# Graph network with one mean layer and three edge-attention layers

A Trainium2 kernel in raw Bass, and a series of changes to it. Each change is traced through the code, then its result is given.

The kernel normalises node features and runs one edge pass with mean aggregation and three with softmax attention, each over tables that it first builds in DRAM. Each pass walks blocks of 1024 dst-ordered edges in windows of 64 nodes; a one-hot matrix `O` maps edges to window rows, and the PE transposes, expands and aggregates through it. Attention keeps a running maximum per node in `Mm`, carries it over block edges through `cr` and `cmat`, and rescales the first window column of `acc` by `pFac`. The loop is software-pipelined into stages A and B over three-slot buffers, with sync loading, GpSimd gathering, and VectorE, ScalarE and PE computing. Every V, P and A entry adds 1 to its `prog` semaphore, and `after` waits for the count that a named entry of a given step reaches.

## The inputs

The reference program's inputs, by name, type and shape:

~~~text
x: float32 [6250, 64]
src: int32 [206250]
dst: int32 [206250]
edge_attr_16: float32 [206250, 16]
edge_attr_32: float32 [206250, 32]
L0_gnn_W1: float32 [80, 64]
L0_gnn_b1: float32 [64]
L0_gnn_Wres: float32 [64, 64]
L0_gnn_bres: float32 [64]
L1_gnn_Wq0: float32 [64, 64]
L1_gnn_bq0: float32 [64]
L1_gnn_Wk0: float32 [64, 64]
L1_gnn_bk0: float32 [64]
L1_gnn_Wv0: float32 [64, 64]
L1_gnn_bv0: float32 [64]
L1_gnn_We0: float32 [32, 64]
L1_gnn_Ws0: float32 [64, 64]
L1_gnn_bs0: float32 [64]
L1_gnn_Wq1: float32 [64, 64]
L1_gnn_bq1: float32 [64]
L1_gnn_Wk1: float32 [64, 64]
L1_gnn_bk1: float32 [64]
L1_gnn_Wv1: float32 [64, 64]
L1_gnn_bv1: float32 [64]
L1_gnn_We1: float32 [32, 64]
L1_gnn_Ws1: float32 [64, 64]
L1_gnn_bs1: float32 [64]
L1_gnn_Wq2: float32 [64, 64]
L1_gnn_bq2: float32 [64]
L1_gnn_Wk2: float32 [64, 64]
L1_gnn_bk2: float32 [64]
L1_gnn_Wv2: float32 [64, 64]
L1_gnn_bv2: float32 [64]
L1_gnn_We2: float32 [32, 64]
L1_gnn_Ws2: float32 [64, 64]
L1_gnn_bs2: float32 [64]
L1_gnn_prelu_a: float32 []
~~~

## The kernel

This version passes the check below.

~~~python
import numpy as np
from contextlib import ExitStack
import concourse.bass as bass
from concourse import mybir
F32 = mybir.dt.float32
I32 = mybir.dt.int32
ALU = mybir.AluOpType
ACT = mybir.ActivationFunctionType
AX = mybir.AxisListType
BIG = 1.0e30
EPS = 1e-5
T = 8
BE = 128 * T
W = 64
class Sizes:
    def __init__(self, n, e):
        self.n = n
        self.e = e
        self.blocks = -(-e // BE)
        self.blocks += self.blocks % 2
        self.tiles = -(-(n + 1 + W) // 128)
        self.nc = self.tiles * 128
        self.idle = n + 1
        self.smax = W + self.blocks + -(-(n + 1) // W) + 3
        assert self.idle + W <= self.nc and self.smax <= 512
class At:
    def __init__(self, i, c):
        self.i, self.c = i, c
    def __add__(self, d):
        return At(self.i, self.c + d)
    def __sub__(self, d):
        return At(self.i, self.c - d)
    @property
    def slot(self):
        return self.c % 3
    def times(self, k, add):
        return self.i * k + (self.c // 3 * k + add)
    def value(self):
        return self.i * 3 + self.c
def gnn_program(nc, z, a):
    ctx = ExitStack()
    with ctx:
        build(nc, z, a, ctx)
def build(nc, z, a, ctx):
    B, NCOL, NT, SM = z.blocks, z.nc, z.tiles, z.smax
    N = z.n
    def sb(name, shape, dt=F32):
        return ctx.enter_context(nc.sbuf_tensor(name, shape, dt))
    def pb(name, shape, dt=F32):
        return ctx.enter_context(nc.psum_tensor(name, shape, dt))
    def sem(name):
        return ctx.enter_context(nc.semaphore(name))
    XR = sb("XR", [128, NT, 64])
    WK = sb("WK", [128, NT, 64])
    hT = sb("hT", [65, NCOL])
    acc = sb("acc", [128, NCOL])
    st = sb("st", [128, 4, NT])
    w1 = sb("w1", [65, 64])
    wr = sb("wr", [65, 64])
    bd16 = sb("bd16", [128, T * 64])
    wkvq = sb("wkvq", [65, 3, 192])
    bd32 = sb("bd32", [128, 3, 256])
    wskip = sb("wskip", [65, 3, 64])
    pra = sb("pra", [64, 1])
    ident = sb("ident", [128, 128])
    cmat = sb("cmat", [128, W])
    e0 = sb("e0", [64, 1])
    ioi = sb("ioi", [128, SM], I32)
    iof = sb("iof", [128, SM])
    bf = sb("bf", [128, SM])
    tbl = sb("tbl", [128, 2, SM], I32)
    ntr = sb("ntr", [128, 1], I32)
    fl = sb("fl", [1, 2, B], I32)
    flf = sb("flf", [1, 2, B])
    wi = sb("wi", [1, 2, B], I32)
    pe_ = sb("pe_", [1, 4, B + 1])
    pcol = sb("pcol", [128, 2, 2])
    cmp_ = sb("cmp_", [128, 2, SM])
    dlh = sb("dlh", [128, 2, 128])
    ones = sb("ones", [128, 128])
    n3 = sb("n3", [1, 2, SM])
    fbuf = sb("fbuf", [64, 2, 512])
    stg = sb("stg", [128, 2, 4, 192])
    G = [sb(f"G{u}", [128, T, 128]) for u in range(3)]
    sdn = [sb(f"sdn{u}", [128, 3 * T], I32) for u in range(3)]
    ea = [sb(f"ea{u}", [128, 256]) for u in range(3)]
    dr = [sb(f"dr{u}", [16, 128], I32) for u in range(3)]
    qw = [sb(f"qw{u}", [W, 64]) for u in range(3)]
    O = [sb(f"O{u}", [128, T, W]) for u in range(3)]
    OTs = [sb(f"OTs{u}", [W, T, 128]) for u in range(3)]
    kj = sb("kj", [128, T, 64])
    vj = [sb(f"vj{u}", [128, T, 64]) for u in range(3)]
    vals = [sb(f"vals{u}", [128, T, 128]) for u in range(3)]
    al = [sb(f"al{u}", [128, 2 * T]) for u in range(3)]
    tb = [sb(f"tb{u}", [16, 128]) for u in range(3)]
    flg = sb("flg", [16, 128])
    Fs = sb("Fs", [16, 128])
    fw = [sb(f"fw{u}", [128, T, 4]) for u in range(3)]
    cont = [sb(f"cont{u}", [128, 1]) for u in range(3)]
    cr = sb("cr", [128, 4])
    pbm = sb("pbm", [W, T + 1])
    X = sb("X", [W, 2, T + 1])
    Mm = sb("Mm", [W, 4])
    df = sb("df", [W, 2])
    fb = sb("fb", [W, 128])
    dd = sb("dd", [128, T, 2])
    pE = [pb(f"pE{u}", [128, T * 64]) for u in range(3)]
    pOT = pb("pOT", [W, T * 128])
    pQ = pb("pQ", [128, 512])
    pY = pOT[:, 0:512]
    pS = pb("pS", [128, 512])
    pG = pb("pG", [128, 512])
    pAT = pS[0:16, 0:128]
    pFb = pS[:, 128:144]
    pMn = pS[0:W, 160:160 + 4 * (T + 1)]
    pMe = pS[:, 200:200 + 4 * T]
    pFac = pG[:, 64:65]
    def dram(name, shape):
        return nc.dram_tensor(name, shape, F32, kind="Internal").ap()
    PT = dram("PT", [NCOL, 64])
    KV = [dram(f"KV{l}", [NCOL, 128]) for l in range(3)]
    QT = [dram(f"QT{l}", [NCOL, 64]) for l in range(3)]
    queue = {k: [] for k in "VAPGS"}
    done = {k: sem(f"done_{k}") for k in "VAPG"}
    count = dict.fromkeys("VAPG", 0)
    def op(k, f, *waits):
        count[k] += 1
        def run(e):
            for s, v in waits:
                e.wait_ge(s, v)
            f(e).then_inc(done[k], 1)
        queue[k].append(run)
        return done[k], count[k]
    def dma(k, s, n, f, *waits):
        def run(e):
            for q, v in waits:
                e.wait_ge(q, v)
            f(e).then_inc(s, 16)
        queue[k].append(run)
        return s, n
    def last(k):
        return done[k], count[k]
    s_w = sem("s_w")
    nw = [0]
    def load(out, src, k="S"):
        nw[0] += 16
        dma(k, s_w, nw[0], lambda e, out=out, src=src: e.dma_start(out, src))
    def row(v, m):
        return v.rearrange("(a m) -> a m", a=1) if m else v
    s_x = sem("s_x")
    s_fl = sem("s_fl")
    x_t = dma("S", s_x, 16, lambda e: e.dma_start(XR[:, :, :], a["x"].rearrange("(t p) c -> p t c", p=128)))
    dma("A", s_fl, 16, lambda e: e.dma_start(fl[:, 0, :], a["dst_first"]))
    fl_t = dma("A", s_fl, 32, lambda e: e.dma_start(fl[:, 1, :], a["dst_last"]))
    zb = op("V", lambda e: e.memset(bd16[:, :], 0.0))
    zb2 = op("V", lambda e: e.memset(bd32[:, :, :], 0.0))
    queue["S"].append(lambda e: e.wait_ge(*zb2))
    load(w1[0:64, :], a["W1"][0:64, :])
    load(w1[64:65, :], row(a["b1"], 1))
    load(wr[0:64, :], a["Wres"])
    load(wr[64:65, :], row(a["bres"], 1))
    for j in range(T):
        load(bd16[16 * j:16 * j + 16, 64 * j:64 * j + 64], a["W1"][64:80, :])
    for l in range(3):
        for m, c in enumerate("kvq"):
            load(wkvq[0:64, l, 64 * m:64 * m + 64], a[f"W{c}{l}"])
            load(wkvq[64:65, l, 64 * m:64 * m + 64], row(a[f"b{c}{l}"], 1))
        for j in range(4):
            load(bd32[32 * j:32 * j + 32, l, 64 * j:64 * j + 64], a[f"We{l}"])
        load(wskip[0:64, l, :], a[f"Ws{l}"])
        load(wskip[64:65, l, :], row(a[f"bs{l}"], 1))
    load(pra[:, :], a["prelu"].rearrange("(a m) -> a m", a=1).to_broadcast([64, 1]))
    w_t = (s_w, nw[0])
    op("G", lambda e: e.memset(ident[:, :], 0.0))
    op("G", lambda e: e.memset(cmat[:, :], 0.0))
    op("G", lambda e: e.memset(e0[:, :], 0.0))
    g0 = op("G", lambda e: e.memset(ones[:, :], 1.0))
    op("G", lambda e: e.affine_select(out=ident[:, :], in_=ident[:, :], compare_op=ALU.not_equal, fill=1.0,
                                      base=0, pattern=[[-1, 128]], channel_multiplier=1), g0)
    op("G", lambda e: e.affine_select(out=cmat[:, :], in_=cmat[:, :], compare_op=ALU.not_equal, fill=1.0,
                                      base=-127, pattern=[[W, W]], channel_multiplier=1))
    op("G", lambda e: e.affine_select(out=e0[:, :], in_=e0[:, :], compare_op=ALU.not_equal, fill=1.0,
                                      base=0, pattern=[[1, 1]], channel_multiplier=1))
    op("G", lambda e: e.iota(ioi[:, :], pattern=[[1, SM]], base=0, channel_multiplier=0))
    g_t = last("G")
    io_t = op("V", lambda e: e.tensor_copy(iof[:, :], ioi[:, :]), g_t)
    op("V", lambda e: e.tensor_copy(flf[:, :, :], fl[:, :, :]), fl_t)
    v = op("V", lambda e: e.tensor_tensor(wi[:, 0, :], fl[:, 1, :], fl[:, 0, :], ALU.subtract))
    v = op("V", lambda e: e.tensor_scalar(wi[:, 1, :], wi[:, 0, :], 6, None, ALU.arith_shift_right), v)
    v = op("V", lambda e: e.memset(pe_[:, :, :], 0.0), v)
    v = op("V", lambda e: e.memset(pe_[:, 3, :], 1.0), v)
    v = op("V", lambda e: e.tensor_copy(pe_[:, 0, 0:B], wi[:, 1, :]), v)
    v = op("V", lambda e: e.tensor_scalar(pe_[:, 0, 0:B], pe_[:, 0, 0:B], 1.0, None, ALU.add), v)
    v = op("V", lambda e: e.tensor_tensor_scan(pe_[:, 1, 1:B + 1], pe_[:, 3, 0:B], pe_[:, 0, 0:B], 0.0,
                                               ALU.mult, ALU.add), v)
    v = op("V", lambda e: e.scalar_tensor_tensor(pe_[:, 2, 0:B], pe_[:, 1, 0:B], -float(W), flf[:, 0, :],
                                                 ALU.mult, ALU.add), v)
    v = op("V", lambda e: e.tensor_tensor(pe_[:, 0, 0:B - 1], pe_[:, 2, 1:B], pe_[:, 2, 0:B - 1], ALU.subtract), v)
    v = op("V", lambda e: e.memset(pe_[:, 0, B - 1:B], 0.0), v)
    HB = B // 2
    for k in range(2):
        op("P", lambda e, k=k: e.matmul(pQ[0:HB, k:k + 1], pe_[:, 1, 1 + k:B + 1:2], ones[0:1, 0:1],
                                        start=True, stop=True), v, g_t)
        op("P", lambda e, k=k: e.matmul(pQ[0:HB, 2 + k:3 + k], pe_[:, 0, k:B:2], ones[0:1, 0:1],
                                        start=True, stop=True))
    p = op("P", lambda e: e.matmul(pQ[:, 4:5], ones[0:1, :], flf[:, 0, 0:1], start=True, stop=True))
    v = op("V", lambda e: e.tensor_copy(pcol[0:HB, :, :], pQ[0:HB, 0:4].rearrange("p (a b) -> p a b", a=2)), p)
    f0 = sb("f0", [128, 1])
    op("V", lambda e: e.tensor_copy(f0[:, :], pQ[:, 4:5]))
    for k in range(2):
        op("V", lambda e, k=k: e.tensor_scalar(cmp_[0:HB, k, :], iof[0:HB, :], pcol[0:HB, 0, k:k + 1], None,
                                               ALU.is_ge), v)
        v2 = op("V", lambda e, k=k: e.tensor_scalar(dlh[0:HB, k, :], ones[0:HB, :], pcol[0:HB, 1, k:k + 1], None,
                                                    ALU.mult))
    for k in range(2):
        op("P", lambda e, k=k: e.matmul(pS[:, 0:SM], ones[0:HB, :], cmp_[0:HB, k, :],
                                        start=k == 0, stop=k == 1), v2)
    for k in range(2):
        p = op("P", lambda e, k=k: e.matmul(pG[:, 0:SM], dlh[0:HB, k, :], cmp_[0:HB, k, :],
                                            start=k == 0, stop=k == 1))
    idle = float(z.idle)
    v = op("V", lambda e: e.scalar_tensor_tensor(bf[:, :], iof[:, :], float(W), pG[:, 0:SM], ALU.mult, ALU.add), p)
    v = op("V", lambda e: e.tensor_scalar(bf[:, :], bf[:, :], f0[:, 0:1], idle, ALU.add, ALU.min), v)
    v3 = op("V", lambda e: e.tensor_scalar(cmp_[:, 0, :], pS[:, 0:SM], float(B), idle, ALU.is_ge, ALU.mult), v)
    v = op("V", lambda e: e.tensor_tensor(bf[:, :], bf[:, :], cmp_[:, 0, :], ALU.max), v3)
    op("V", lambda e: e.tensor_copy(tbl[:, 1, :], bf[:, :]), v)
    op("V", lambda e: e.tensor_scalar(tbl[:, 0, :], pS[:, 0:SM], float(B - 1), None, ALU.min))
    v = op("V", lambda e: e.tensor_scalar(n3[:, 0, :], iof[0:1, :], 3.0, 2.0, ALU.mult, ALU.add))
    v = op("V", lambda e: e.tensor_scalar(n3[:, 0, :], n3[:, 0, :], pe_[:, 1, B:B + 1], None, ALU.is_le), v)
    v = op("V", lambda e: e.tensor_reduce(n3[:, 1, 0:1], n3[:, 0, :], AX.X, ALU.add), v)
    t_t = op("V", lambda e: e.tensor_copy(ntr[0:1, :], n3[:, 1, 0:1]), v)
    op("V", lambda e: e.memset(hT[64:65, :], 1.0))
    op("V", lambda e: e.memset(pMe, 0.0))
    op("V", lambda e: e.memset(flg[:, :], 0.0))
    op("V", lambda e: e.memset(acc[:, :], 0.0))
    for u in range(3):
        op("V", lambda e, u=u: e.memset(vals[u][:, :, 64:128], 1.0))
    def norm_rows(xt):
        bank = [pQ, pY]
        v = op("V", lambda e: e.tensor_reduce(st[:, 0, :], XR[:, :, :], AX.X, ALU.add), xt)
        v = op("V", lambda e: e.tensor_scalar(st[:, 0, :], st[:, 0, :], 1.0 / 64, None, ALU.mult), v)
        v = op("V", lambda e: e.tensor_tensor(WK[:, :, :], XR[:, :, :], st[:, 0, :].unsqueeze(2).to_broadcast(
            [128, NT, 64]), ALU.subtract), v)
        sq = acc[:, 0:NT * 64].rearrange("p (t c) -> p t c", c=64)
        v = op("V", lambda e: e.tensor_tensor(sq, WK[:, :, :], WK[:, :, :], ALU.mult), v)
        v = op("V", lambda e: e.tensor_reduce(st[:, 1, :], sq, AX.X, ALU.add), v)
        v = op("V", lambda e: e.tensor_scalar(st[:, 1, :], st[:, 1, :], 1.0 / 64, EPS, ALU.mult, ALU.add), v)
        s = op("A", lambda e: e.activation(st[:, 2, :], st[:, 1, :], ACT.Sqrt), v)
        v = op("V", lambda e: e.reciprocal(st[:, 3, :], st[:, 2, :]), s)
        v = op("V", lambda e: e.tensor_tensor(WK[:, :, :], WK[:, :, :], st[:, 3, :].unsqueeze(2).to_broadcast(
            [128, NT, 64]), ALU.mult), v)
        op("V", lambda e: e.memset(acc[:, 0:NT * 64], 0.0))
        evs = []
        for c in range(-(-NT // 4)):
            m = min(4, NT - 4 * c)
            for j in range(m):
                w = [v, g_t] if c < 2 else [evs[c - 2]]
                pt = op("P", lambda e, c=c, j=j: e.transpose(bank[c % 2][0:64, 128 * j:128 * j + 128],
                                                             WK[:, 4 * c + j, :], ident[:, :]), *w)
            evs.append(op("A", lambda e, c=c, m=m: e.activation(
                hT[0:64, 512 * c:512 * c + 128 * m], bank[c % 2][0:64, 0:128 * m], ACT.Relu), pt))
        return evs
    s_t = [sem(f"s_t{l}") for l in range(2)]
    nt = [0, 0]
    def tables(evs, lhs_n, weights, outs):
        bank = [pE[0], pE[1]]
        free = []
        for c in range(-(-NT // 2)):
            m = min(2, NT - 2 * c)
            g = (c // 2) % 2
            for j in range(m):
                w = [evs[c // 2]] + ([free[c - 2]] if c >= 2 else [w_t])
                pt = op("P", lambda e, c=c, j=j: e.matmul(
                    bank[c % 2][:, lhs_n * j:lhs_n * j + lhs_n], hT[:, 256 * c + 128 * j:256 * c + 128 * j + 128],
                    weights, start=True, stop=True), *w)
            w = [pt] + ([(s_t[g], nt[g])] if c % 2 == 0 and nt[g] else [])
            ev = op("A", lambda e, c=c, m=m, g=g: e.activation(
                stg[:, g, 2 * (c % 2):2 * (c % 2) + m, 0:lhs_n],
                bank[c % 2][:, 0:lhs_n * m].rearrange("p (t c) -> p t c", t=m), ACT.Copy), *w)
            free.append(ev)
            if c % 2 == 1 or 2 * c + m >= NT:
                t0, tn = 4 * (c // 2), min(4, NT - 4 * (c // 2))
                for tab, c0, cn in outs:
                    nt[g] += 16
                    dma("S", s_t[g], nt[g], lambda e, tab=tab, t0=t0, tn=tn, g=g, c0=c0, cn=cn: e.dma_start(
                        tab[128 * t0:128 * (t0 + tn), :].rearrange("(t p) c -> p t c", p=128),
                        stg[:, g, 0:tn, c0:c0 + cn]), ev)
        return [(s_t[0], nt[0]), (s_t[1], nt[1])]
    def fold(kind, l, vt):
        bank = [pQ, pY]
        evs = []
        lhs = wr[:, :] if kind == "mean" else wskip[:, l, :]
        for c in range(-(-NCOL // 512)):
            n = min(512, NCOL - 512 * c)
            sl = slice(512 * c, 512 * c + n)
            wc = slice(0, n)
            buf = fbuf[:, 0, 0:n]
            buf2 = fbuf[:, 1, 0:n]
            w = [w_t, vt] if c < 2 else [evs[c - 2]]
            pt = op("P", lambda e, c=c, sl=sl, n=n: e.matmul(bank[c % 2][0:64, 0:n], lhs, hT[:, sl],
                                                             start=True, stop=True), *w)
            v = last("V")
            if kind == "mean":
                v = op("V", lambda e, sl=sl, buf=buf: e.tensor_scalar(buf, acc[64:128, sl], 1.0, None, ALU.max), vt, v)
            else:
                v = op("V", lambda e, sl=sl, buf=buf: e.tensor_scalar(buf, acc[64:128, sl], 1e-16, None, ALU.add), vt, v)
            v = op("V", lambda e, buf=buf: e.reciprocal(buf, buf), v)
            v = op("V", lambda e, buf=buf, sl=sl: e.tensor_tensor(buf, acc[0:64, sl], buf, ALU.mult), v)
            v = op("V", lambda e, buf=buf, c=c, n=n: e.tensor_tensor(buf, buf, bank[c % 2][0:64, 0:n], ALU.add), v, pt)
            if kind == "mean":
                v = op("V", lambda e, buf=buf, sl=sl: e.tensor_scalar(hT[0:64, sl], buf, 0.0, None, ALU.max), v)
            elif kind == "mid":
                v = op("V", lambda e, buf=buf, buf2=buf2: e.tensor_scalar(buf2, buf, 0.0, pra[:, 0:1], ALU.min,
                                                                         ALU.mult), v)
                v = op("V", lambda e, buf=buf, buf2=buf2, sl=sl: e.scalar_tensor_tensor(
                    hT[0:64, sl], buf, 0.0, buf2, ALU.max, ALU.add), v)
            else:
                v = op("V", lambda e, buf=buf, sl=sl: e.tensor_copy(hT[0:64, sl], buf), v)
            op("V", lambda e, sl=sl: e.memset(acc[:, sl], 0.0))
            evs.append(v)
        return evs
    def add_rows(evs):
        bank = [pE[0], pE[1]]
        out = []
        for c in range(-(-NT // 8)):
            m = min(8, NT - 8 * c)
            for j in range(m):
                t = 8 * c + j
                w = [evs[t // 4]] + ([out[c - 2]] if c >= 2 else [])
                pt = op("P", lambda e, c=c, j=j, t=t: e.transpose(bank[c % 2][:, 64 * j:64 * j + 64],
                                                                  hT[0:64, 128 * t:128 * t + 128],
                                                                  ident[0:64, 0:64]), *w)
            out.append(op("V", lambda e, c=c, m=m: e.tensor_tensor(
                XR[:, 8 * c:8 * c + m, :], XR[:, 8 * c:8 * c + m, :],
                bank[c % 2][:, 0:64 * m].rearrange("p (t c) -> p t c", t=m), ALU.add), pt))
        return out
    spare = sem("spare")
    def edge_pass(name, kind, l, heads, start, qtab, kvtab, eat, ready):
        H, C = heads, 64 // heads
        scale = 1.0 / float(np.sqrt(np.float32(C)))
        att = kind == "att"
        if att:
            order = {
                "V": ["B flag", "B scan", "A O", "A last", "A cont", "B fw", "B cr", "A kj", "B pbm", "B X",
                      "B Mm", "B df", "A vj", "A prod", "B d", "A alpha", "B vals", "B facc", "B acc"],
                "P": ["B aT", "A e0", "A e1", "B Fb"] + [f"A OT{m}" for m in range(T)]
                     + [f"B Mn{j}" for j in range(T + 1)] + [f"A q{j}" for j in range(T)]
                     + [f"B Me{j}" for j in range(T)] + ["B fac"] + [f"B agg{j}" for j in range(T)],
                "A": ["A tb", "A OTs", "B fb", "B w"],
            }
        else:
            order = {
                "V": ["A O", "B acc"],
                "P": [f"A OT{m}" for m in range(T)] + [f"B agg{j}" for j in range(T)]
                     + ["A e0"] + [f"A q{j}" for j in range(T)],
                "A": ["A OTs", "A relu"],
            }
        prog = {k: sem(f"{name}_{k}") for k in "VPA"}
        s_i = [sem(f"{name}_i{u}") for u in range(3)]
        s_l = [sem(f"{name}_l{u}") for u in range(3)]
        s_g = [sem(f"{name}_g{u}") for u in range(3)]
        stage = {k: {o[2:]: o[0] for o in order[k]} for k in order}
        pos = {k: {o[2:]: n for n, o in enumerate(order[k])} for k in order}
        K = {k: len(order[k]) for k in order}
        NL = 4 if att else 2
        def val(k, o, s):
            t1 = s + 1 if stage[k][o] == "B" else s
            return (t1 + 3).times(3 * K[k], 0) + (t1.c % 3) * K[k] + pos[k][o] + 1
        def after(e, k, o, s):
            e.wait_ge(prog[k], val(k, o, s))
        def hold(e):
            e.sem_inc(spare, 1)
        def ge16(e, sems, per, s):
            e.wait_ge(sems[s.slot], s.times(16 * per, 16 * per))
        def v_O(e, s):
            u = s.slot
            ge16(e, s_i, 1, s)
            after(e, "P", "agg7", s - 3)
            return e.scalar_tensor_tensor(
                O[u][:, :, :], sdn[u][:, T:2 * T].unsqueeze(2).to_broadcast([128, T, W]),
                bf[:, bass.ds(s.value(), 1)],
                iof[:, 0:W].unsqueeze(1).to_broadcast([128, T, W]), ALU.subtract, ALU.is_equal)
        def v_last(e, s):
            u = s.slot
            after(e, "P", f"Mn{T}", s - 3)
            return e.tensor_tensor(fw[u][:, :, H:H + 1], sdn[u][:, T:2 * T].unsqueeze(2),
                                   sdn[u][:, 2 * T:3 * T].unsqueeze(2), ALU.not_equal)
        def v_cont(e, s):
            u, before = s.slot, (s - 1).slot
            if isinstance(s.i, int) and s.i == 0 and s.c == 0:
                return e.memset(cont[u][:, :], 0.0)
            return e.tensor_scalar(cont[u][:, :], sdn[before][:, 2 * T - 1:2 * T],
                                   bf[:, bass.ds(s.value(), 1)], None, ALU.is_equal)
        def v_kj(e, s):
            u = s.slot
            ge16(e, s_g, T, s)
            after(e, "P", "e1", s)
            after(e, "V", "alpha", s - 1)
            return e.tensor_tensor(kj[:, :, :], G[u][:, :, 0:64],
                                   pE[u][:, :].rearrange("p (j c) -> p j c", c=64), ALU.add)
        def v_vj(e, s):
            u = s.slot
            return e.tensor_tensor(vj[u][:, :, :], G[u][:, :, 64:128],
                                   pE[u][:, :].rearrange("p (j c) -> p j c", c=64), ALU.add)
        def v_prod(e, s):
            after(e, "V", "kj", s)
            after(e, "P", "q7", s)
            return e.tensor_tensor(kj[:, :, :], kj[:, :, :], pQ[:, :].rearrange("p (j c) -> p j c", c=64), ALU.mult)
        def v_alpha(e, s):
            u = s.slot
            after(e, "V", "prod", s)
            return e.tensor_reduce(al[u][:, 0:H * T].rearrange("p (h j) -> p j h", h=H),
                                   kj[:, :, :].rearrange("p j (h c) -> p j h c", h=H), AX.X, ALU.add)
        def v_flag(e, s):
            u = s.slot
            after(e, "A", "tb", s)
            after(e, "V", "scan", s - 1)
            return e.tensor_tensor(flg[0:H * T, 1:128], tb[u][0:H * T, 0:127], tb[u][0:H * T, 1:128], ALU.subtract)
        def v_scan(e, s):
            after(e, "V", "flag", s)
            after(e, "P", "aT", s)
            return e.tensor_tensor_scan(Fs[0:H * T, :], flg[0:H * T, :], pAT[0:H * T, :], -BIG, ALU.add, ALU.max)
        def v_fw(e, s):
            u = s.slot
            after(e, "P", "Fb", s)
            after(e, "V", "last", s)
            return e.tensor_tensor(fw[u][:, :, 0:H], pFb[:, 0:H * T].rearrange("p (h j) -> p j h", h=H),
                                   fw[u][:, :, H:H + 1].to_broadcast([128, T, H]), ALU.mult)
        def v_cr(e, s):
            u = s.slot
            after(e, "V", "cont", s)
            return e.tensor_scalar(cr[:, 0:H + 1], pMe[:, (T - 1) * (H + 1):T * (H + 1)], cont[u][:, 0:1], None,
                                   ALU.mult)
        pmn = pMn[:, 0:(T + 1) * (H + 1)].rearrange("p (j h) -> p j h", h=H + 1)
        pme = pMe[:, 0:T * (H + 1)].rearrange("p (j h) -> p j h", h=H + 1)
        def v_pbm(e, s):
            after(e, "P", f"Mn{T}", s)
            after(e, "V", "X", s - 1)
            return e.tensor_scalar(pbm[:, :], pmn[:, :, H], -1.0, BIG, ALU.add, ALU.mult)
        def v_X(e, s):
            after(e, "V", "pbm", s)
            return e.tensor_tensor(X[:, 0:H, :], pmn[:, :, 0:H].rearrange("p j h -> p h j"),
                                   pbm[:, :].unsqueeze(1).to_broadcast([W, H, T + 1]), ALU.add)
        def v_Mm(e, s):
            after(e, "V", "X", s)
            return e.tensor_reduce(Mm[:, 0:H], X[:, 0:H, :], AX.X, ALU.max)
        def v_df(e, s):
            after(e, "V", "Mm", s)
            return e.tensor_tensor(df[:, 0:H], X[:, 0:H, T], Mm[:, 0:H], ALU.subtract)
        def v_d(e, s):
            u = s.slot
            after(e, "P", "Me7", s)
            return e.tensor_tensor(dd[:, :, 0:H], al[u][:, 0:H * T].rearrange("p (h j) -> p j h", h=H),
                                   pme[:, :, 0:H], ALU.subtract)
        def v_vals(e, s):
            u = s.slot
            after(e, "A", "w", s)
            after(e, "V", "vj", s)
            return e.tensor_tensor(vals[u][:, :, 0:64], vj[u][:, :, :], vals[u][:, :, 64:128], ALU.mult)
        base_of = {}
        def v_facc(e, s):
            base_of[s.c] = e.value_load(tbl[0:1, 1, bass.ds(s.value(), 1)], min_val=0, max_val=z.idle)
            after(e, "P", "agg7", s)
            after(e, "V", "acc", s - 1)
            c = acc[:, bass.ds(base_of[s.c], 1)]
            return e.tensor_scalar(c, c, pFac, None, ALU.mult)
        def v_acc(e, s):
            if att:
                after(e, "V", "facc", s)
            else:
                base_of[s.c] = e.value_load(tbl[0:1, 1, bass.ds(s.value(), 1)], min_val=0, max_val=z.idle)
                after(e, "V", "acc", s - 1)
            after(e, "P", "agg7", s)
            c = acc[:, bass.ds(base_of[s.c], W)]
            return e.tensor_tensor(c, c, pG[:, 0:64], ALU.add)
        def p_e0(e, s):
            u = s.slot
            ge16(e, s_l, NL, s)
            if att:
                after(e, "V", "vj", s - 3)
                return e.matmul(pE[u][:, 0:256], ea[u][:, 0:128], bd32[:, l, :], start=True, stop=True)
            after(e, "A", "relu", s - 3)
            return e.matmul(pE[u][:, :], ea[u][:, 0:128], bd16[:, :], start=True, stop=False)
        def p_e1(e, s):
            u = s.slot
            return e.matmul(pE[u][:, 256:512], ea[u][:, 128:256], bd32[:, l, :], start=True, stop=True)
        def p_OT(e, s, m):
            u = s.slot
            if m == 0:
                after(e, "V", "O", s)
                after(e, "A", "OTs", s - 1)
                hold(e)
            return e.transpose(pOT[:, 128 * m:128 * m + 128], O[u][:, m, :], ident[:, :])
        def p_q(e, s, j):
            u = s.slot
            if j == 0:
                after(e, "A", "OTs", s)
                if att:
                    after(e, "V", "prod", s - 1)
            out = pQ if att else pE[u]
            return e.matmul(out[:, 64 * j:64 * j + 64], OTs[u][:, j, :], qw[u][:, :],
                            start=att, stop=att or j == T - 1)
        def p_aT(e, s):
            u = s.slot
            after(e, "V", "alpha", s)
            hold(e)
            return e.transpose(pAT[0:H * T, :], al[u][:, 0:H * T], ident[:, :])
        def p_Fb(e, s):
            after(e, "V", "scan", s)
            hold(e)
            return e.transpose(pFb[:, 0:H * T], Fs[0:H * T, :], ident[0:H * T, 0:H * T])
        def p_Mn(e, s, j):
            u = s.slot
            if j == 0:
                after(e, "V", "cr", s)
            lhs = cmat[:, :] if j == T else O[u][:, j, :]
            rhs = cr[:, 0:H + 1] if j == T else fw[u][:, j, 0:H + 1]
            return e.matmul(pmn[:, j, :], lhs, rhs, start=True, stop=True)
        def p_Me(e, s, j):
            u = s.slot
            if j == 0:
                after(e, "V", "Mm", s)
            return e.matmul(pme[:, j, :], OTs[u][:, j, :], Mm[:, 0:H + 1],
                            start=True, stop=True)
        def p_agg(e, s, j):
            u = s.slot
            if j == 0:
                if att:
                    after(e, "V", "vals", s)
                else:
                    after(e, "A", "relu", s)
                if not att:
                    after(e, "V", "acc", s - 1)
            return e.matmul(pG[:, 0:64], vals[u][:, j, :], O[u][:, j, :], start=j == 0, stop=j == T - 1)
        def p_fac(e, s):
            after(e, "A", "fb", s)
            after(e, "V", "acc", s - 1)
            return e.matmul(pFac, fb[:, :], e0[:, :], start=True, stop=True)
        def a_tb(e, s):
            u = s.slot
            ge16(e, s_l, NL, s)
            after(e, "V", "flag", s - 3)
            return e.activation(tb[u][0:H * T, :], dr[u][0:H * T, :], ACT.Copy, scale=BIG)
        def a_OTs(e, s):
            u = s.slot
            after(e, "P", "OT7", s)
            after(e, "P", "Me7" if att else "q7", s - 3)
            return e.activation(OTs[u][:, :, :], pOT[:, :].rearrange("p (a b) -> p a b", a=T), ACT.Copy)
        def a_fb(e, s):
            after(e, "V", "df", s)
            after(e, "P", "fac", s - 1)
            return e.activation(
                fb[:, :].rearrange("p (a h c) -> p a h c", a=2, h=H),
                df[:, 0:H].unsqueeze(1).unsqueeze(3).to_broadcast([64, 2, H, C]), ACT.Exp, scale=scale)
        def a_w(e, s):
            u = s.slot
            after(e, "V", "d", s)
            after(e, "P", "agg7", s - 3)
            return e.activation(vals[u][:, :, 64:128].rearrange("p j (h c) -> p j h c", h=H),
                                dd[:, :, 0:H].unsqueeze(3).to_broadcast([128, T, H, C]), ACT.Exp, scale=scale)
        def a_relu(e, s):
            u = s.slot
            after(e, "P", "q7", s)
            after(e, "P", "agg7", s - 3)
            return e.activation(vals[u][:, :, 0:64], pE[u][:, :].rearrange("p (j c) -> p j c", c=64), ACT.Relu)
        table = {"V": dict(O=v_O, last=v_last, cont=v_cont, kj=v_kj, vj=v_vj, prod=v_prod, alpha=v_alpha,
                           flag=v_flag, scan=v_scan, fw=v_fw, cr=v_cr, pbm=v_pbm, X=v_X, Mm=v_Mm, df=v_df,
                           d=v_d, vals=v_vals, facc=v_facc, acc=v_acc),
                 "P": dict(e0=p_e0, e1=p_e1, OT=p_OT, q=p_q, aT=p_aT, Fb=p_Fb, Mn=p_Mn, Me=p_Me, agg=p_agg,
                           fac=p_fac),
                 "A": dict(tb=a_tb, OTs=a_OTs, fb=a_fb, w=a_w, relu=a_relu)}
        def emit(e, k, t, stages):
            for n, o in enumerate(order[k]):
                if o[0] not in stages:
                    e.wait_ge(prog[k], (t + 4).times(3 * K[k], 0) + (t + 4).c % 3 * K[k] + n)
                    e.sem_inc(prog[k], 1)
                    continue
                s = t if o[0] == "B" else t + 1
                f = table[k].get(o[2:])
                if f is None:
                    part = o[2:].rstrip("0123456789")
                    table[k][part](e, s, int(o[2 + len(part):])).then_inc(prog[k], 1)
                else:
                    f(e, s).then_inc(prog[k], 1)
        def count_of(e):
            return e.value_load(ntr[0:1, 0:1], min_val=1, max_val=(SM - 1) // 3)
        def engine(k):
            def run(e):
                for w in start[k]:
                    e.wait_ge(*w)
                e.sem_inc(prog[k], 3 * K[k])
                n = count_of(e)
                emit(e, k, At(0, -1), "A")
                with e.Fori(0, n) as i:
                    for c in range(3):
                        emit(e, k, At(i, c), "AB")
                emit(e, k, At(n, 0), "B")
                e.wait_ge(prog[k], val_end(k, n))
                hold(e)
            return run
        def val_end(k, n):
            return n * (3 * K[k]) + 5 * K[k]
        def loads(e, s):
            u = s.slot
            b = e.value_load(tbl[0:1, 0, bass.ds(s.value(), 1)], min_val=0, max_val=B - 1)
            base = e.value_load(tbl[0:1, 1, bass.ds(s.value(), 1)], min_val=0, max_val=z.idle)
            after(e, "V", "cont" if att else "O", s - 2 if att else s - 3)
            e.dma_start(sdn[u][:, :], a["sdn"][bass.ds(b, 1)].rearrange("a p c -> (a p) c")).then_inc(s_i[u], 16)
            after(e, "P", "q7", s - 3)
            e.dma_start(ea[u][:, 0:eat.shape[2]], eat[bass.ds(b, 1)].rearrange("a p c -> (a p) c")).then_inc(s_l[u], 16)
            e.dma_start(qw[u][:, :], qtab[bass.ds(base, W), :]).then_inc(s_l[u], 16)
            if att:
                after(e, "A", "tb", s - 3)
                for h in range(2):
                    e.dma_start(dr[u][T * h:T * h + T, :],
                                a["dr"][bass.ds(b, 1)].rearrange("a p c -> (a p) c")).then_inc(s_l[u], 16)
        def sync(e):
            for w in ready:
                e.wait_ge(*w)
            n = count_of(e)
            loads(e, At(0, 0))
            with e.Fori(0, n) as i:
                for c in (1, 2, 3):
                    loads(e, At(i, c))
        def gathers(e, s):
            u = s.slot
            ge16(e, s_i, 1, s)
            hold(e)
            after(e, "V", "vj", s - 3)
            hold(e)
            for j in range(T):
                e.indirect_dma_start(G[u][:, j, :], None, kvtab,
                                     bass.IndirectOffsetOnAxis(ap=sdn[u][:, j:j + 1], axis=0)).then_inc(s_g[u], 16)
        def pool(e):
            for w in ready:
                e.wait_ge(*w)
            n = count_of(e)
            gathers(e, At(0, 0))
            with e.Fori(0, n) as i:
                for c in (1, 2, 3):
                    gathers(e, At(i, c))
        for k in "VPA":
            queue[k].append(engine(k))
        queue["S"].append(sync)
        if att:
            queue["G"].append(pool)
    evs = norm_rows(x_t)
    ready = tables(evs, 64, w1[:, :], [(PT, 0, 64)])
    vt = last("V")
    edge_pass("m", "mean", 0, 1, {"V": [t_t], "P": [w_t, vt], "A": [t_t]}, PT, None, a["ea16"], ready + [t_t])
    evs = fold("mean", 0, last("V"))
    out = add_rows(evs)
    evs = norm_rows(out[-1])
    for l in range(3):
        ready = tables(evs, 192, wkvq[:, l, :], [(KV[l], 0, 128), (QT[l], 128, 64)])
        vt = op("V", lambda e: e.memset(Mm[:, :], 1.0))
        edge_pass(f"a{l}", "att", l, 2 if l < 2 else 1, {"V": [], "P": [vt], "A": [vt]},
                  QT[l], KV[l], a["ea32"], ready + [t_t])
        evs = fold("mid" if l < 2 else "last", l, last("V"))
    out = add_rows(evs)
    s_o = sem("s_o")
    full = N // 128
    o1 = dma("S", s_o, 16, lambda e: e.dma_start(
        a["out"][0:128 * full, :].rearrange("(t p) c -> p t c", p=128), XR[:, 0:full, :]), out[-1])
    if N % 128:
        o1 = dma("S", s_o, 32, lambda e: e.dma_start(a["out"][128 * full:N, :], XR[0:N % 128, full, :]))
    queue["S"].append(lambda e: e.wait_ge(*o1))
    block = ctx.enter_context(nc.Block())
    @block.sync
    def _(e):
        for f in queue["S"]:
            f(e)
    @block.gpsimd
    def _(e):
        for f in queue["G"]:
            f(e)
    @block.scalar
    def _(e):
        for f in queue["A"]:
            f(e)
    @block.vector
    def _(e):
        for f in queue["V"]:
            f(e)
    @block.tensor
    def _(e):
        for f in queue["P"]:
            f(e)
def layout(x, src, dst, edge_attr_16, edge_attr_32, z):
    ep = z.blocks * BE
    out = {}
    xp = np.zeros((z.nc, 64), np.float32)
    xp[:z.n] = x
    out["x"] = xp
    s = np.zeros(ep, np.int32)
    s[:z.e] = src
    d = np.full(ep, z.n, np.int32)
    d[:z.e] = dst
    s3 = s.reshape(z.blocks, T, 128)
    d3 = d.reshape(z.blocks, T, 128)
    nx = np.full((z.blocks, T, 128), -1, np.int32)
    nx[:, :, :127] = d3[:, :, 1:]
    out["sdn"] = np.ascontiguousarray(np.concatenate([s3, d3, nx], axis=1).transpose(0, 2, 1))
    out["dr"] = np.ascontiguousarray(d3)
    dfl = d.reshape(z.blocks, BE)
    out["dst_first"] = np.ascontiguousarray(dfl[:, 0]).reshape(1, -1)
    out["dst_last"] = np.ascontiguousarray(dfl[:, -1]).reshape(1, -1)
    e16 = np.zeros((ep, 16), np.float32)
    e16[:z.e] = edge_attr_16
    out["ea16"] = np.ascontiguousarray(e16.reshape(z.blocks, T, 128, 16).transpose(0, 1, 3, 2)).reshape(
        z.blocks, T * 16, 128)
    e32 = np.zeros((ep, 32), np.float32)
    e32[:z.e] = edge_attr_32
    out["ea32"] = np.ascontiguousarray(e32.reshape(z.blocks, 2, 4, 128, 32).transpose(0, 2, 4, 1, 3)).reshape(
        z.blocks, 128, 256)
    return out
def arrays_of(inputs, z):
    out = layout(*(np.asarray(inputs[k]) for k in ("x", "src", "dst", "edge_attr_16", "edge_attr_32")), z)
    for k in ("W1", "b1", "Wres", "bres"):
        out[k] = np.asarray(inputs["L0_gnn_" + k])
    for l in range(3):
        for k in ("Wq", "bq", "Wk", "bk", "Wv", "bv", "We", "Ws", "bs"):
            out[f"{k}{l}"] = np.asarray(inputs[f"L1_gnn_{k}{l}"])
    out["prelu"] = np.asarray(inputs["L1_gnn_prelu_a"]).reshape(1)
    return out
def kernel(**inputs):
    import concourse.bacc as bacc
    from concourse.bass_utils import run_bass_kernel_spmd
    z = Sizes(inputs["x"].shape[0], inputs["src"].shape[0])
    arrays = arrays_of(inputs, z)
    nc = bacc.Bacc("TRN2", target_bir_lowering=False, num_devices=1)
    a = {k: nc.dram_tensor(f"in_{k}", v.shape, mybir.dt.from_np(v.dtype), kind="ExternalInput").ap()
         for k, v in arrays.items()}
    a["out"] = nc.dram_tensor("out_0", (z.n, 64), F32, kind="ExternalOutput").ap()
    gnn_program(nc, z, a)
    r = run_bass_kernel_spmd(nc, [{f"in_{k}": v for k, v in arrays.items()}], core_ids=[0])
    return r.results[0]["out_0"]
~~~

## The check

Each version is built for the chip and then run in the instruction-level simulator with its race detector on. The run must end, and the outputs must be finite and agree with the reference within bounds. A version can fail by a data race (a PSUM bank conflict among them), a semaphore race, a deadlock, NaN or inf, wrong values, a read of memory that it has not written, or a refusal by the build. The simulator fills memory that was never written with NaN and refuses most reads of bytes that still belong to an earlier tile.

## Change 1, to the kernel above

~~~diff
--- before.py
+++ after.py
@@ -178,7 +178,7 @@
     op("G", lambda e: e.affine_select(out=ident[:, :], in_=ident[:, :], compare_op=ALU.not_equal, fill=1.0,
                                       base=0, pattern=[[-1, 128]], channel_multiplier=1), g0)
     op("G", lambda e: e.affine_select(out=cmat[:, :], in_=cmat[:, :], compare_op=ALU.not_equal, fill=1.0,
-                                      base=-127, pattern=[[W, W]], channel_multiplier=1))
+                                      base=-127, pattern=[[128, W]], channel_multiplier=1))
     op("G", lambda e: e.affine_select(out=e0[:, :], in_=e0[:, :], compare_op=ALU.not_equal, fill=1.0,
                                       base=0, pattern=[[1, 1]], channel_multiplier=1))
     op("G", lambda e: e.iota(ioi[:, :], pattern=[[1, SM]], base=0, channel_multiplier=0))
@@ -540,7 +540,7 @@
             u = s.slot
             ge16(e, s_l, NL, s)
             after(e, "V", "flag", s - 3)
-            return e.activation(tb[u][0:H * T, :], dr[u][0:H * T, :], ACT.Copy, scale=BIG)
+            return e.activation(tb[u][0:H * T, :], dr[u][0:H * T, :], ACT.Identity, scale=BIG)
         def a_OTs(e, s):
             u = s.slot
             after(e, "P", "OT7", s)
~~~

The change widens the column step of the `cmat` pattern from `W` to 128 and computes `tb` with `ACT.Identity` instead of `ACT.Copy`. Two things are to be checked: whether `cmat` still holds every 1.0 that the `Mn8` carry from `cr` needs, and whether `ACT.Identity` applies `scale=BIG` to the int32 `dr` so that `v_flag` gets the same differences.

`affine_select` writes `fill=1.0` where `-127 + p + step*i` is zero. Step 64 gives (127, 0) and (63, 1); step 128 leaves (127, 0). `Mn8` multiplies `cmat` by `cr`, so row 0 of `pmn[:, 8, :]` receives `cr[127]`. A block's last edge sits at j = 7, p = 127, and `cont` compares its dst with the new base. Blocks run upward from `dst_first` to `dst_last`, so only the base node, row 0, can own edges of the previous block. Row 1 gets count 0, `v_pbm` makes that -1.0e30, and the maximum ignores it.

The Trainium skill's page "ScalarE: Activation LUTs" gives ACTIVATE as `func(scale * in + bias)` in fp32 and puts identity in every table set with a budget of one ULP. `smax <= 512` keeps ids below 28,480, so the products stay under 3e34. Equal ids give equal products and a difference of 0; neighbouring ids give about -1.0e30, as `v_scan` needs. Both places hold.

Verdict: it passes the check.

Result: the version passed the check.

## Change 2, to the kernel above

~~~diff
--- before.py
+++ after.py
@@ -232,6 +232,7 @@
     op("V", lambda e: e.memset(hT[64:65, :], 1.0))
     op("V", lambda e: e.memset(pMe, 0.0))
     op("V", lambda e: e.memset(flg[:, :], 0.0))
+    op("V", lambda e: e.memset(Mm[:, :], 1.0))
     op("V", lambda e: e.memset(acc[:, :], 0.0))
     for u in range(3):
         op("V", lambda e, u=u: e.memset(vals[u][:, :, 64:128], 1.0))
@@ -368,8 +369,6 @@
             return (t1 + 3).times(3 * K[k], 0) + (t1.c % 3) * K[k] + pos[k][o] + 1
         def after(e, k, o, s):
             e.wait_ge(prog[k], val(k, o, s))
-        def hold(e):
-            e.sem_inc(spare, 1)
         def ge16(e, sems, per, s):
             e.wait_ge(sems[s.slot], s.times(16 * per, 16 * per))
         def v_O(e, s):
@@ -489,7 +488,6 @@
             if m == 0:
                 after(e, "V", "O", s)
                 after(e, "A", "OTs", s - 1)
-                hold(e)
             return e.transpose(pOT[:, 128 * m:128 * m + 128], O[u][:, m, :], ident[:, :])
         def p_q(e, s, j):
             u = s.slot
@@ -503,11 +501,9 @@
         def p_aT(e, s):
             u = s.slot
             after(e, "V", "alpha", s)
-            hold(e)
             return e.transpose(pAT[0:H * T, :], al[u][:, 0:H * T], ident[:, :])
         def p_Fb(e, s):
             after(e, "V", "scan", s)
-            hold(e)
             return e.transpose(pFb[:, 0:H * T], Fs[0:H * T, :], ident[0:H * T, 0:H * T])
         def p_Mn(e, s, j):
             u = s.slot
@@ -596,7 +592,6 @@
                         emit(e, k, At(i, c), "AB")
                 emit(e, k, At(n, 0), "B")
                 e.wait_ge(prog[k], val_end(k, n))
-                hold(e)
             return run
         def val_end(k, n):
             return n * (3 * K[k]) + 5 * K[k]
@@ -625,9 +620,9 @@
         def gathers(e, s):
             u = s.slot
             ge16(e, s_i, 1, s)
-            hold(e)
+            e.sem_inc(spare, 1)
             after(e, "V", "vj", s - 3)
-            hold(e)
+            e.sem_inc(spare, 1)
             for j in range(T):
                 e.indirect_dma_start(G[u][:, j, :], None, kvtab,
                                      bass.IndirectOffsetOnAxis(ap=sdn[u][:, j:j + 1], axis=0)).then_inc(s_g[u], 16)
@@ -653,7 +648,7 @@
     evs = norm_rows(out[-1])
     for l in range(3):
         ready = tables(evs, 192, wkvq[:, l, :], [(KV[l], 0, 128), (QT[l], 128, 64)])
-        vt = op("V", lambda e: e.memset(Mm[:, :], 1.0))
+        vt = last("V")
         edge_pass(f"a{l}", "att", l, 2 if l < 2 else 1, {"V": [], "P": [vt], "A": [vt]},
                   QT[l], KV[l], a["ea32"], ready + [t_t])
         evs = fold("mid" if l < 2 else "last", l, last("V"))
~~~

The change fills `Mm` once during setup instead of before each attention layer, starts those passes from `last("V")`, and drops every `hold` outside `gathers`. Two things are to be checked: whether the PE transposes stay ordered behind their waits without the `spare` increments, and whether column `H` of `Mm` is 1.0 whenever `p_Me` reads it, in all three layers.

`hold(e)` is `e.sem_inc(spare, 1)`, and no `wait_ge` names `spare`. In `p_OT`, `p_aT` and `p_Fb` the `after` calls still stand in front of the transposes on the PE queue, so those keep their order.

The setup memset puts 1.0 in all four columns of `Mm`, and `v_Mm` writes `Mm[:, 0:H]`. Layers 0 and 1 have H = 2: they overwrite columns 0 and 1, and `p_Me` finds 1.0 in column 2. Layer 2 has H = 1, so `p_Me` reads column 1 as its count, and there head 1's maxima from layer 1's last step remain. A row without edges, such as one past node n or any row of an idle window, holds -1.0e30.

An edge on such a row gets -1.0e30 in `pMe` instead of 1. Where a block boundary splits a node's edges, `cont` is 1 on partition 127, and `cr` and `cmat` carry the value into `pmn[0, 8, 1]`. `v_pbm` then forms (-1.0e30 - 1) * 1.0e30 = -1.0e60, which overflows fp32 to -inf in `pbm`.

Verdict: it produces NaN or inf.

Result: the version produced NaN or inf.

~~~text
NonfiniteError: pbm has 1 nonfinite elements, 0.1736111111111111%
~~~

## Change 3, to the kernel above

This one passes the check and is taken as given; later changes start from it.

~~~diff
--- before.py
+++ after.py
@@ -489,7 +489,6 @@
             if m == 0:
                 after(e, "V", "O", s)
                 after(e, "A", "OTs", s - 1)
-                hold(e)
             return e.transpose(pOT[:, 128 * m:128 * m + 128], O[u][:, m, :], ident[:, :])
         def p_q(e, s, j):
             u = s.slot
@@ -503,7 +502,6 @@
         def p_aT(e, s):
             u = s.slot
             after(e, "V", "alpha", s)
-            hold(e)
             return e.transpose(pAT[0:H * T, :], al[u][:, 0:H * T], ident[:, :])
         def p_Fb(e, s):
             after(e, "V", "scan", s)
~~~

## Change 4, on top of change 3

~~~diff
--- before.py
+++ after.py
@@ -232,6 +232,7 @@
     op("V", lambda e: e.memset(hT[64:65, :], 1.0))
     op("V", lambda e: e.memset(pMe, 0.0))
     op("V", lambda e: e.memset(flg[:, :], 0.0))
+    op("V", lambda e: e.memset(Mm[:, :], 1.0))
     op("V", lambda e: e.memset(acc[:, :], 0.0))
     for u in range(3):
         op("V", lambda e, u=u: e.memset(vals[u][:, :, 64:128], 1.0))
@@ -368,8 +369,6 @@
             return (t1 + 3).times(3 * K[k], 0) + (t1.c % 3) * K[k] + pos[k][o] + 1
         def after(e, k, o, s):
             e.wait_ge(prog[k], val(k, o, s))
-        def hold(e):
-            e.sem_inc(spare, 1)
         def ge16(e, sems, per, s):
             e.wait_ge(sems[s.slot], s.times(16 * per, 16 * per))
         def v_O(e, s):
@@ -460,7 +459,7 @@
         base_of = {}
         def v_facc(e, s):
             base_of[s.c] = e.value_load(tbl[0:1, 1, bass.ds(s.value(), 1)], min_val=0, max_val=z.idle)
-            after(e, "P", "agg7", s)
+            after(e, "P", "fac", s)
             after(e, "V", "acc", s - 1)
             c = acc[:, bass.ds(base_of[s.c], 1)]
             return e.tensor_scalar(c, c, pFac, None, ALU.mult)
@@ -505,7 +504,6 @@
             return e.transpose(pAT[0:H * T, :], al[u][:, 0:H * T], ident[:, :])
         def p_Fb(e, s):
             after(e, "V", "scan", s)
-            hold(e)
             return e.transpose(pFb[:, 0:H * T], Fs[0:H * T, :], ident[0:H * T, 0:H * T])
         def p_Mn(e, s, j):
             u = s.slot
@@ -527,12 +525,11 @@
                     after(e, "V", "vals", s)
                 else:
                     after(e, "A", "relu", s)
-                if not att:
-                    after(e, "V", "acc", s - 1)
+                after(e, "V", "acc", s - 1)
             return e.matmul(pG[:, 0:64], vals[u][:, j, :], O[u][:, j, :], start=j == 0, stop=j == T - 1)
         def p_fac(e, s):
             after(e, "A", "fb", s)
-            after(e, "V", "acc", s - 1)
+            after(e, "V", "facc", s - 1)
             return e.matmul(pFac, fb[:, :], e0[:, :], start=True, stop=True)
         def a_tb(e, s):
             u = s.slot
@@ -594,7 +591,6 @@
                         emit(e, k, At(i, c), "AB")
                 emit(e, k, At(n, 0), "B")
                 e.wait_ge(prog[k], val_end(k, n))
-                hold(e)
             return run
         def val_end(k, n):
             return n * (3 * K[k]) + 5 * K[k]
@@ -623,9 +619,9 @@
         def gathers(e, s):
             u = s.slot
             ge16(e, s_i, 1, s)
-            hold(e)
+            e.sem_inc(spare, 1)
             after(e, "V", "vj", s - 3)
-            hold(e)
+            e.sem_inc(spare, 1)
             for j in range(T):
                 e.indirect_dma_start(G[u][:, j, :], None, kvtab,
                                      bass.IndirectOffsetOnAxis(ap=sdn[u][:, j:j + 1], axis=0)).then_inc(s_g[u], 16)
@@ -651,7 +647,7 @@
     evs = norm_rows(out[-1])
     for l in range(3):
         ready = tables(evs, 192, wkvq[:, l, :], [(KV[l], 0, 128), (QT[l], 128, 64)])
-        vt = op("V", lambda e: e.memset(Mm[:, :], 1.0))
+        vt = last("V")
         edge_pass(f"a{l}", "att", l, 2 if l < 2 else 1, {"V": [], "P": [vt], "A": [vt]},
                   QT[l], KV[l], a["ea32"], ready + [t_t])
         evs = fold("mid" if l < 2 else "last", l, last("V"))
~~~

The change fills `Mm` once at setup instead of per attention layer, removes the remaining engine `hold` calls, and rearranges the waits among `facc`, `agg`, `fac` and `acc`. Two things are to be checked: whether the reads of `pG` by `v_facc` and `v_acc` never overlap `fac` or `agg` writes, and whether `Mm[:, H]` is 1.0 for each layer's `H`.

`order["P"]` has 46 entries, with `fac` the 38th and `agg0` to `agg7` the last eight. For step 0 `v_facc` now waits for 4 × 46 + 38 = 222 on `prog["P"]`, where `agg7` stands at 230. It reads `pFac = pG[:, 64:65]`. `p_agg` writes `pG[:, 0:64]` after `vals` of s and `acc` of s - 1, and V runs `vals`, `facc`, `acc` in that order.

Once `vals` of step 0 is done, the PE may run the eight `agg` matmuls while V passes at 222 and reads `pFac`. Nothing orders `v_facc` against `agg7`. The columns differ, but `pG` is one 2 KiB bank, and the Trainium skill's page "PSUM — Partial Sum Buffer" forbids two engines on one bank and quadrant at once, with disjoint columns included. `v_acc` does wait for `agg7`, so its own read is apart.

`Mm` hides a second fault: layers with H = 2 overwrite column 1, which layer 2, with H = 1, reads as its count. The first attention layer runs earlier, so the race on `pG` is met first.

Verdict: it fails with a data race.

Result: the version failed with a data race.

~~~text
PsumBankConflict: PSUM bank conflict (core 0): DVE READ(pG) and the earlier PE WRITE(pG) both use PSUM bank 7, partitions 0-31, and nothing orders them: the earlier instruction is PE instruction #5386 and engine DVE is only synchronized with PE instructions through #5378. Two engines may not access one 2048-byte PSUM bank within the same 32-partition quadrant at the same time, reads included and whether or not their bytes overlap (here partitions 0-127 on PE and 0-127 on DVE): the bank is one single-ported RAM per partition and the hardware does not arbitrate. On trn2 the NEFF runs to completion and NRT reports TRAINIUM_NC_ERROR_TYPE_PSUM_COLLISION (NRT_EXEC_COMPLETED_WITH_ERR, code 1004), a colliding read can return corrupted data and a colliding Activation or DVE write is mostly dropped; measured for every pairing of a PE write, an Activation read or write and a DVE read or write in one block, clean across quadrants and across banks. Order the two with a semaphore wait, or put them on different banks. (neuron-cc's scheduler fences such pairs, in a pass concourse does not run; Tile serializes the accesses to each PSUM bank.)
[cut]
~~~
